# Raw Bass two-layer GNN kernel: dense pass over all nodes, then a sorted-edge pass with segmented scans, neighbour tables and indirect gathers and scatters

A Trainium2 kernel in raw Bass, reviewed for correctness before it was run.

## The reference

~~~python
import numpy as np
import jax
import jax.numpy as jnp
def _softmax(x, axis=-1):
    return jax.nn.softmax(x, axis=axis)
def _gelu(x):
    return jax.nn.gelu(x, approximate=True)
def _silu(x):
    return jax.nn.silu(x)
def _sigmoid(x):
    return jax.nn.sigmoid(x)
def _layernorm(x, axis=-1, eps=1e-05):
    m = jnp.mean(x, axis=axis, keepdims=True)
    v = jnp.var(x, axis=axis, keepdims=True)
    return (x - m) / jnp.sqrt(v + eps)
def _scatter_add(tgt, idx, src, axis=0):
    return tgt.at[idx].add(src)
def _segment_sum(src, seg, n):
    return jax.ops.segment_sum(src, seg, n)
kernel_name = 'mk_gnn_preln_d2_gnn_r64_2385e5'
def setup_inputs(seed: int=0):
    np.random.seed(seed)
    _w = jnp.asarray
    def _rec_inputs():
        import jax
        import jax.numpy as jnp
        _gk = jax.random.key(seed)
        x = -0.0001006 + 1 * jax.random.normal(jax.random.fold_in(_gk, 1), (50000, 96), jnp.float32)
        src = jax.random.randint(jax.random.fold_in(_gk, 2), (12500,), 0, 50000, jnp.int32)
        dst = jax.random.randint(jax.random.fold_in(_gk, 3), (12500,), 0, 50000, jnp.int32)
        _o = jnp.argsort(dst, stable=True)
        src = src[_o]
        dst = dst[_o]
        edge_attr_96 = 5.93493e-05 + 1.00006 * jax.random.normal(jax.random.fold_in(_gk, 12), (12500, 96), jnp.float32)
        return (x, src, dst, edge_attr_96)
    x, src, dst, edge_attr_96 = _rec_inputs()
    def _L0_gnn_setup():
        import jax, jax.numpy as jnp
        import numpy as np
        N_NODES = 50000
        N_EDGES = 12500
        H_FEATS = 96
        N_LAYERS = 3
        def _sage_conv(x, src, dst, W_self, W_neigh, b):
            msg = x[src]
            s = jax.ops.segment_sum(msg, dst, num_segments=N_NODES)
            deg = jax.ops.segment_sum(jnp.ones(src.shape, x.dtype), dst, num_segments=N_NODES)
            h_neigh = s / jnp.maximum(deg, 1.0)[:, None]
            return x @ W_self.T + b + h_neigh @ W_neigh.T
        key = jax.random.key(seed)
        k1, k2, k3, k4, k5 = jax.random.split(key, 5)
        in_feat = jax.random.normal(k1, (N_NODES, H_FEATS), dtype=jnp.float32)
        src = jax.random.randint(k2, (N_EDGES,), 0, N_NODES, dtype=jnp.int64)
        dst = jax.random.randint(k3, (N_EDGES,), 0, N_NODES, dtype=jnp.int64)
        scale = 1.0 / np.sqrt(H_FEATS)
        W_self = jax.random.uniform(k4, (H_FEATS, H_FEATS), jnp.float32, -scale, scale)
        W_neigh = jax.random.uniform(k5, (H_FEATS, H_FEATS), jnp.float32, -scale, scale)
        b = jnp.zeros((H_FEATS,), jnp.float32)
        return {'in_feat': in_feat, 'src': src, 'dst': dst, 'W_self': W_self, 'W_neigh': W_neigh, 'b': b}
    _L0_gnn_all = _L0_gnn_setup()
    _L0_gnn_in = {k: v for k, v in _L0_gnn_all.items() if k in ('W_self', 'W_neigh', 'b')}
    del _L0_gnn_all
    def _L1_gnn_setup():
        import jax, jax.numpy as jnp
        import numpy as np
        N_NODES = 50000
        N_EDGES = 12500
        NIN = 96
        NOUT = 96
        key = jax.random.key(seed)
        ks = jax.random.split(key, 10)
        s = 1.0 / np.sqrt(NIN)
        so = 1.0 / np.sqrt(NOUT)
        return {'x': jax.random.normal(ks[0], (N_NODES, NIN), dtype=jnp.float32), 'edge_index': jax.random.randint(ks[1], (2, N_EDGES), 0, N_NODES, dtype=jnp.int64), 'edge_attr': jax.random.normal(ks[2], (N_EDGES, NIN), dtype=jnp.float32), 'W_edge': jax.random.uniform(ks[3], (NIN, NIN), jnp.float32, -s, s), 'b_edge': jax.random.uniform(ks[4], (NIN,), jnp.float32, -s, s), 'eps': jnp.zeros((), dtype=jnp.float32), 'W1': jax.random.uniform(ks[5], (NOUT, NIN), jnp.float32, -s, s), 'b1': jax.random.uniform(ks[6], (NOUT,), jnp.float32, -s, s), 'W2': jax.random.uniform(ks[7], (NOUT, NOUT), jnp.float32, -so, so), 'b2': jax.random.uniform(ks[8], (NOUT,), jnp.float32, -so, so)}
    _L1_gnn_all = _L1_gnn_setup()
    _L1_gnn_in = {k: v for k, v in _L1_gnn_all.items() if k in ('W_edge', 'b_edge', 'eps', 'W1', 'b1', 'W2', 'b2')}
    del _L1_gnn_all
    return {'x': x, 'src': src, 'dst': dst, 'edge_attr_96': edge_attr_96, 'L0_gnn_W_self': _L0_gnn_in['W_self'], 'L0_gnn_W_neigh': _L0_gnn_in['W_neigh'], 'L0_gnn_b': _L0_gnn_in['b'], 'L1_gnn_W_edge': _L1_gnn_in['W_edge'], 'L1_gnn_b_edge': _L1_gnn_in['b_edge'], 'L1_gnn_eps': _L1_gnn_in['eps'], 'L1_gnn_W1': _L1_gnn_in['W1'], 'L1_gnn_b1': _L1_gnn_in['b1'], 'L1_gnn_W2': _L1_gnn_in['W2'], 'L1_gnn_b2': _L1_gnn_in['b2']}
def reference(x, src, dst, edge_attr_96, L0_gnn_W_self, L0_gnn_W_neigh, L0_gnn_b, L1_gnn_W_edge, L1_gnn_b_edge, L1_gnn_eps, L1_gnn_W1, L1_gnn_b1, L1_gnn_W2, L1_gnn_b2):
    import jax
    import jax.numpy as jnp
    def _L0_gnn_ref(in_feat, src, dst, W_self, W_neigh, b):
        import jax, jax.numpy as jnp
        import numpy as np
        N_NODES = 50000
        N_EDGES = 12500
        H_FEATS = 96
        N_LAYERS = 3
        def _sage_conv(x, src, dst, W_self, W_neigh, b):
            msg = x[src]
            s = jax.ops.segment_sum(msg, dst, num_segments=N_NODES)
            deg = jax.ops.segment_sum(jnp.ones(src.shape, x.dtype), dst, num_segments=N_NODES)
            h_neigh = s / jnp.maximum(deg, 1.0)[:, None]
            return x @ W_self.T + b + h_neigh @ W_neigh.T
        h = in_feat
        for i in range(N_LAYERS):
            h = _sage_conv(h, src, dst, W_self, W_neigh, b)
            if i < N_LAYERS - 1:
                h = jax.nn.relu(h)
        return h
    def _L1_gnn_ref(x, edge_index, edge_attr, W_edge, b_edge, eps, W1, b1, W2, b2):
        import jax, jax.numpy as jnp
        import numpy as np
        N_NODES = 50000
        N_EDGES = 12500
        NIN = 96
        NOUT = 96
        ea = edge_attr @ W_edge.T + b_edge
        src, dst = (edge_index[0], edge_index[1])
        msg = jax.nn.relu(x[src] + ea)
        aggr = jax.ops.segment_sum(msg, dst, num_segments=N_NODES)
        h = (1.0 + eps) * x + aggr
        h = jax.nn.relu(h @ W1.T + b1)
        return h @ W2.T + b2
    edge_index = jnp.stack([src, dst])
    h = jnp.maximum(_layernorm(x, axis=-1), 0.0)
    x = x + _L0_gnn_ref(h, src, dst, L0_gnn_W_self, L0_gnn_W_neigh, L0_gnn_b)
    h = jnp.maximum(_layernorm(x, axis=-1), 0.0)
    x = x + _L1_gnn_ref(h, edge_index, edge_attr_96, L1_gnn_W_edge, L1_gnn_b_edge, L1_gnn_eps, L1_gnn_W1, L1_gnn_b1, L1_gnn_W2, L1_gnn_b2)
    return x
_drawn_inputs = setup_inputs
def setup_inputs(seed=0):
    import zlib
    import numpy as np
    out = dict(_drawn_inputs(seed))
    spreads = {'L0_gnn_b': (0.0, 0.1)}
    factors = {'L1_gnn_b_edge': 8.0}
    for name, (base, spread) in spreads.items():
        noise = np.random.default_rng([zlib.crc32(name.encode()), seed]).standard_normal(out[name].shape)
        drawn = base * np.exp(spread * noise) if base else spread * noise
        out[name] = jnp.asarray(drawn.astype(out[name].dtype))
    for name, factor in factors.items():
        out[name] = (out[name] * factor).astype(out[name].dtype)
    return out
~~~

## The kernel

A first version; none has passed the check yet.

The kernel computes both residual layers for all 50000 nodes as if no node had neighbours, in 40 software-pipelined pairs of tiles. It then recomputes the 12500 edge slots (padded to 12800): source and destination rows are gathered, segment sums become scans masked by `same`, and per-layer neighbour means are kept in DRAM tables that a node-to-slot map indexes. The last stage forms the edge messages and the MLP and scatters the row at each segment's end over the dense result. Hand-written semaphores, with counts kept by `Tally`, order the five engines and the DMAs.

~~~python
from collections import Counter
from contextlib import ExitStack, contextmanager
import numpy as np
import concourse.bass as bass
from concourse import mybir
N_NODES = 50000
N_EDGES = 12500
H = 96
LN_EPS = 1e-5
P = 128
HALF = 5
UNIT = 2 * HALF
COLS = HALF * P
K1 = H + 1
PAIRS = -(-N_NODES // (UNIT * P))
ROWS = N_NODES // (P * UNIT) * UNIT
SLOTS = -(-N_EDGES // (UNIT * P)) * UNIT * P
ETILES = SLOTS // P
EUNITS = ETILES // UNIT
CHUNKS = 2 * EUNITS
FULL_ROWS = N_EDGES // P
REST = N_EDGES - FULL_ROWS * P
MAP_ROWS = 80
BIG = 1 << 17
f32, bf16, i32 = mybir.dt.float32, mybir.dt.bfloat16, mybir.dt.int32
ALU = mybir.AluOpType
ACT = mybir.ActivationFunctionType
class Tally:
    def __init__(self):
        self.base, self.now, self.per, self.i = Counter(), Counter(), {}, None
    def at(self, name, k=1):
        fixed = self.base[name] + self.now[name] + k
        if self.i is None or not self.per.get(name):
            return fixed
        return self.i * self.per[name] + fixed
    def take(self, name, n=1):
        value = self.at(name)
        self.now[name] += n
        return value
    @contextmanager
    def loop(self, engine, times, per):
        self.base.update(self.now)
        self.now.clear()
        with engine.Fori(0, times) as i:
            self.i, self.per = i, per
            yield i
            for name, n in self.now.items():
                assert n == per.get(name, 0), (name, n, per.get(name))
        self.i, self.per = None, {}
        self.now.clear()
        for name, n in per.items():
            self.base[name] += n * times
LN_TICKS = 15
RSQRT_BITS = float(0x5F3759DF - (1 << 22) - (1 << 30))
NODES_TWICE = {"F0": 6, "F1": 6, "F2": 8, "N0": 4, "N1": 4, "z1": 2, "z2": 2}
def build(nc, x, src, dst, edge_attr, w_self, w_neigh, b_self, w_edge, b_edge, eps, w1, b1, w2, b2, out):
    slot_of_node = nc.dram_tensor("slot_of_node", (N_NODES, 1), i32, kind="Internal").ap()
    x_slots = nc.dram_tensor("x_slots", (2 * EUNITS, P, UNIT * H), f32, kind="Internal").ap()
    table = [nc.dram_tensor(f"neigh_table{l}", (SLOTS, H), f32, kind="Internal").ap() for l in range(3)]
    edge_rows = nc.dram_tensor("edge_rows", (SLOTS, H), f32, kind="Internal").ap()
    with ExitStack() as ctx:
        def sb(name, shape, dt=f32):
            return ctx.enter_context(nc.sbuf_tensor(name, shape, dt))
        def sem(name):
            return ctx.enter_context(nc.semaphore(name))
        ident = sb("ident", [P, P])
        w_raw = sb("w_raw", [H, 5, H])
        WS = sb("WS", [K1, K1])
        WN = sb("WN", [K1, K1])
        WE = sb("WE", [K1, H])
        W1 = sb("W1", [K1, H])
        W1S = sb("W1S", [K1, H])
        W2 = sb("W2", [K1, H])
        eps1 = sb("eps1", [P, 1])
        rows_i = sb("rows_i", [ETILES, 3, P], i32)
        rows_f = sb("rows_f", [ETILES, 3, P])
        cont = sb("cont", [ETILES, P])
        x_idx = sb("x_idx", [P, 2 * ETILES], i32)
        end_idx = sb("end_idx", [P, ETILES, 2], i32)
        q_idx = sb("q_idx", [P, ETILES], i32)
        big = sb("big", [MAP_ROWS, N_NODES // MAP_ROWS], i32)
        iring = sb("iring", [P, 2, UNIT], i32)
        ering = sb("ering", [P, 2, UNIT, 2], i32)
        qring = sb("qring", [P, 2, UNIT], i32)
        xn = sb("xn", [P, 2, UNIT, H])
        x1n = sb("x1n", [P, 2, UNIT, H])
        z1 = sb("z1", [P, UNIT, K1])
        z2 = sb("z2", [P, UNIT, K1])
        ha = sb("ha", [K1, COLS])
        hb = sb("hb", [K1, COLS])
        ga = sb("ga", [K1, COLS])
        gb = sb("gb", [K1, COLS])
        state = sb("state", [K1, 2 * SLOTS])
        same = sb("same", [K1, SLOTS], bf16)
        xg = sb("xg", [P, 2, UNIT, H])
        G = sb("G", [P, 2, HALF, H])
        T = sb("T", [P, 2, HALF, H])
        S = sb("S", [K1, 2, COLS])
        rdeg = sb("rdeg", [P, ETILES])
        er = sb("er", [P, HALF, H])
        st = sb("st", [P, UNIT, 6])
        mean = sb("mean", [P, UNIT])
        diff = sb("diff", [P, UNIT])
        var = sb("var", [P, UNIT])
        rstd = sb("rstd", [P, UNIT])
        F = {f"F{k}": ctx.enter_context(nc.psum_tensor(f"F{k}", [P, 1024], f32)) for k in range(3)}
        Nb = {f"N{k}": ctx.enter_context(nc.psum_tensor(f"N{k}", [P, 512], f32)) for k in range(2)}
        full = {k: sem(f"{k}_full") for k in (*F, *Nb)}
        done = {k: sem(f"{k}_done") for k in (*F, *Nb)}
        z_full = {k: sem(f"{k}_full") for k in ("z1", "z2")}
        ln_tick = sem("ln_tick")
        x_in = [sem(f"x_in{u}") for u in range(2)]
        y_out = [sem(f"y_out{u}") for u in range(2)]
        xg_in = [sem(f"xg_in{u}") for u in range(2)]
        xg_out = [sem(f"xg_out{u}") for u in range(2)]
        zg_full = sem("zg_full")
        idx_copied = sem("idx_copied")
        map_in = [sem(f"map_in{u}") for u in range(2)]
        q_in = [sem(f"q_in{u}") for u in range(2)]
        q_copied = sem("q_copied")
        pool_order = sem("pool_order")
        g_zero = [sem(f"g_zero{u}") for u in range(2)]
        g_in = [sem(f"g_in{u}") for u in range(2)]
        scanned = sem("scanned")
        deg_done = sem("deg_done")
        t_full = sem("t_full")
        t_out = [sem(f"t_out{u}") for u in range(2)]
        loaded_w = sem("loaded_w")
        loaded_b = sem("loaded_b")
        loaded_rows = sem("loaded_rows")
        loaded_dst = sem("loaded_dst")
        consts_pool = sem("consts_pool")
        consts_dve = sem("consts_dve")
        weights_t = sem("weights_t")
        weights_sb = sem("weights_sb")
        rows_ready = sem("rows_ready")
        rows_t = sem("rows_t")
        idx_ready = sem("idx_ready")
        same_ready = sem("same_ready")
        dve_prep = sem("dve_prep")
        map_cleared = sem("map_cleared")
        edges_copied = sem("edges_copied")
        e_in = [sem(f"e_in{u}") for u in range(2)]
        state_copied = sem("state_copied")
        x1_tick = sem("x1_tick")
        h_mixed = sem("h_mixed")
        yo = [sem(f"yo{u}") for u in range(2)]
        def node_rows(t, pair):
            own = t[0:P * ROWS, :].rearrange("(p r) f -> p r f", p=P)
            return own[:, bass.ds(pair * UNIT, UNIT), :]
        def last_rows(t):
            return t[N_NODES - P * UNIT:N_NODES, :].rearrange("(p r) f -> p r f", p=P)
        def slot_rows(t, chunk):
            return t[bass.ds(chunk * COLS, COLS), :].rearrange("(t p) f -> p t f", p=P)
        block = ctx.enter_context(nc.Block())
        @block.sync
        def _(sp):
            t = Tally()
            for n, w in enumerate((w_self, w_neigh, w_edge, w1, w2)):
                sp.dma_start(w_raw[:, n, :], w).then_inc(loaded_w, 16)
            sp.dma_start(xn[:, 0], node_rows(x, 0)).then_inc(x_in[0], 16)
            sp.wait_ge(consts_dve, 1)
            cut = FULL_ROWS * P
            for k, (v, off) in enumerate(((src, 0), (dst, 0), (dst, 1))):
                sp.dma_start(rows_i[0:FULL_ROWS, k, :], v[off:off + cut].rearrange("(t p) -> t p", p=P))\
                    .then_inc(loaded_rows, 16)
                sp.dma_start(rows_i[FULL_ROWS:FULL_ROWS + 1, k, 0:REST - off],
                             v[cut + off:N_EDGES].rearrange("(t p) -> t p", t=1)).then_inc(loaded_rows, 16)
            sp.dma_start(slot_of_node.rearrange("(p r) a -> p (r a)", p=MAP_ROWS), big[:])\
                .then_inc(map_cleared, 16)
            sp.dma_start(xn[:, 1], node_rows(x, 1)).then_inc(x_in[1], 16)
            sp.wait_ge(consts_dve, 3)
            for m, b in ((WS, b_self), (WE, b_edge), (W1, b1), (W1S, b1), (W2, b2)):
                sp.dma_start(m[H:K1, 0:H], b.rearrange("(a f) -> a f", a=1)).then_inc(loaded_b, 16)
            sp.dma_start(eps1[:], eps.rearrange("(a f) -> a f", a=1).broadcast_to([P, 1])).then_inc(loaded_b, 16)
            dst_all = state[:, SLOTS:SLOTS + N_EDGES].bitcast(i32)
            dst_row = dst.rearrange("(a e) -> a e", a=1)
            sp.dma_start(dst_all[0:H, :], dst_row.broadcast_to([H, N_EDGES])).then_inc(loaded_dst, 16)
            sp.dma_start(dst_all[H:K1, :], dst_row).then_inc(loaded_dst, 16)
            sp.dma_start(edge_rows[0:N_EDGES, :].rearrange("(r s) f -> r (s f)", r=4 * 25),
                         edge_attr.rearrange("(r s) f -> r (s f)", r=4 * 25)).then_inc(edges_copied, 16)
            sp.wait_ge(consts_pool, 2)
            pad = SLOTS - N_EDGES
            sp.dma_start(edge_rows[N_EDGES:SLOTS, :].rearrange("(r s) f -> r s f", s=3),
                         G[0:pad // 3, 0, 0:3, :]).then_inc(edges_copied, 16)
            def nodes(pair, u, first, second, load, load_last=False, store_last=False):
                if second:
                    t.take("N0")
                if first:
                    t.take("N1")
                    n = t.take("N0")
                    if load or load_last:
                        sp.wait_ge(done["N0"], n + 1)
                        rows = last_rows(x) if load_last else node_rows(x, pair + 2)
                        sp.dma_start(xn[:, u], rows).then_inc(x_in[u], 16)
                if second:
                    sp.wait_ge(done["N1"], t.take("N1") + 1)
                    if store_last:
                        sp.wait_ge(y_out[0], 16 * (PAIRS // 2))
                        sp.wait_ge(y_out[1], 16 * (PAIRS // 2 - 1))
                    rows = last_rows(out) if store_last else node_rows(out, pair - 1)
                    sp.dma_start(rows, x1n[:, 1 - u]).then_inc(y_out[1 - u], 16)
            t.take("N0")
            nodes(0, 0, True, False, True)
            nodes(1, 1, True, True, True)
            with t.loop(sp, (PAIRS - 6) // 2, {"N0": 4, "N1": 4}) as i:
                for u in range(2):
                    nodes(2 * i + 2 + u, u, True, True, True)
            nodes(PAIRS - 4, 0, True, True, True)
            nodes(PAIRS - 3, 1, True, True, False, load_last=True)
            nodes(PAIRS - 2, 0, True, True, False)
            nodes(PAIRS - 1, 1, True, True, False)
            nodes(PAIRS, 0, False, True, False, store_last=True)
            t2 = Tally()
            with t2.loop(sp, EUNITS, {"u": 1}) as i:
                for u in range(2):
                    sp.wait_ge(xg_in[u], 16 * UNIT * t2.at("u"))
                    sp.dma_start(x_slots[bass.ds(2 * i + u, 1), :, :].rearrange("a p c -> (a p) c"),
                                 xg[:, u].rearrange("p t f -> p (t f)")).then_inc(xg_out[u], 16)
                t2.take("u")
            for l in range(3):
                with t.loop(sp, EUNITS, {"T": 2}) as i:
                    for u in range(2):
                        sp.wait_ge(t_full, t.take("T"))
                        sp.dma_start(slot_rows(table[l], 2 * i + u), T[:, u]).then_inc(t_out[u], 16)
            sp.wait_ge(t_out[0], 16 * 3 * EUNITS)
            sp.wait_ge(t_out[1], 16 * 3 * EUNITS)
            sp.wait_ge(xg_out[0], 16 * EUNITS)
            sp.wait_ge(xg_out[1], 16 * EUNITS)
            sp.wait_ge(edges_copied, 32)
            def last_loads(i, u):
                for k, j in ((0, i), (1, i + EUNITS)):
                    sp.dma_start(xg[:, 0, k * HALF:(k + 1) * HALF, :].rearrange("p t f -> p (t f)"),
                                 x_slots[bass.ds(j, 1), :, u * HALF * H:(u + 1) * HALF * H]
                                 .rearrange("a p c -> (a p) c")).then_inc(e_in[u], 16)
                sp.dma_start(T[:, 0], slot_rows(table[2], 2 * i + u)).then_inc(e_in[u], 16)
                sp.dma_start(er[:], slot_rows(edge_rows, 2 * i + u)).then_inc(e_in[u], 16)
            with t.loop(sp, EUNITS, {"N1": 4}) as i:
                for u in range(2):
                    sp.wait_ge(done["N1"], t.take("N1", 2))
                    last_loads(i, u)
            sp.wait_ge(yo[0], 16 * HALF * EUNITS)
            sp.wait_ge(yo[1], 16 * HALF * EUNITS)
        @block.gpsimd
        def _(pool):
            t = Tally()
            pool.memset(ident[:], 0.0).then_inc(consts_pool, 1)
            pool.memset(G[:], 0.0).then_inc(consts_pool, 1)
            pool.wait_ge(consts_pool, 2)
            pool.affine_select(out=ident[:], in_=ident[:], compare_op=ALU.not_equal, fill=1.0, base=0,
                               pattern=[[-1, P]], channel_multiplier=1).then_inc(consts_pool, 1)
            pool.iota(end_idx[:, :, 1], pattern=[[P, ETILES]], base=0, channel_multiplier=1)\
                .then_inc(consts_pool, 1)
            pool.wait_ge(consts_pool, 4)
            def order():
                pool.sem_inc(pool_order, 1)
            def copy_indices(to, of):
                pool.tensor_copy(to, of).then_inc(idx_copied, 1)
                pool.wait_ge(idx_copied, t.take("copy"))
                order()
            def map_unit(unit, u, first):
                if not first:
                    pool.wait_ge(map_in[u], 16 * UNIT * t.at("map", 0))
                    order()
                copy_indices(ering[:, u], end_idx[:, bass.ds(unit * UNIT, UNIT), :])
                for k in range(UNIT):
                    pool.indirect_dma_start(
                        out=slot_of_node, out_offset=bass.IndirectOffsetOnAxis(ap=ering[:, u, k, 0:1], axis=0),
                        in_=ering[:, u, k, 1:2], in_offset=None, bounds_check=N_NODES - 1,
                        oob_is_err=False).then_inc(map_in[u], 16)
            def map_lookup(unit, u):
                copy_indices(iring[:, u], x_idx[:, bass.ds(unit * UNIT, UNIT)])
                for k in range(UNIT):
                    pool.indirect_dma_start(
                        out=qring[:, u, k:k + 1], out_offset=None, in_=slot_of_node,
                        in_offset=bass.IndirectOffsetOnAxis(ap=iring[:, u, k:k + 1], axis=0),
                        bounds_check=N_NODES - 1, oob_is_err=False).then_inc(q_in[u], 16)
            def rows_unit(unit, u, first):
                if not first:
                    pool.wait_ge(xg_out[u], 16 * t.at("rows", 0))
                    order()
                    pool.wait_ge(zg_full, t.at("zg") - 2)
                    order()
                t.take("zg")
                copy_indices(iring[:, u], x_idx[:, bass.ds(unit * UNIT, UNIT)])
                for k in range(UNIT):
                    pool.indirect_dma_start(
                        out=xg[:, u, k, :], out_offset=None, in_=x,
                        in_offset=bass.IndirectOffsetOnAxis(ap=iring[:, u, k:k + 1], axis=0),
                        bounds_check=N_NODES - 1, oob_is_err=False).then_inc(xg_in[u], 16)
            pool.wait_ge(idx_ready, 3)
            pool.wait_ge(map_cleared, 16)
            map_unit(0, 0, True)
            map_unit(1, 1, True)
            t.take("map")
            with t.loop(pool, EUNITS // 2 - 1, {"copy": 2, "map": 1}) as i:
                for u in range(2):
                    map_unit(2 * i + 2 + u, u, False)
                t.take("map")
            for u in range(2):
                pool.wait_ge(map_in[u], 16 * UNIT * (EUNITS // 2))
            with t.loop(pool, EUNITS // 2, {"copy": 2, "q": 1}) as i:
                for u in range(2):
                    map_lookup(2 * i + u, u)
                for u in range(2):
                    pool.wait_ge(q_in[u], 16 * UNIT * t.at("q"))
                    order()
                    pool.tensor_copy(q_idx[:, bass.ds((2 * i + u) * UNIT, UNIT)], qring[:, u])\
                        .then_inc(q_copied, 1)
                t.take("q")
            rows_unit(0, 0, True)
            rows_unit(1, 1, True)
            t.take("rows")
            with t.loop(pool, EUNITS - 1, {"copy": 2, "rows": 1, "zg": 2}) as i:
                for u in range(2):
                    rows_unit(2 * i + 2 + u, u, False)
                t.take("rows")
            def neighbours(l, i, u):
                pool.wait_ge(g_zero[u], t.at("g"))
                order()
                copy_indices(iring[:, u, 0:HALF], q_idx[:, bass.ds((2 * i + u) * HALF, HALF)])
                for k in range(HALF):
                    pool.indirect_dma_start(
                        out=G[:, u, k, :], out_offset=None, in_=table[l],
                        in_offset=bass.IndirectOffsetOnAxis(ap=iring[:, u, k:k + 1], axis=0),
                        bounds_check=SLOTS - 1, oob_is_err=False).then_inc(g_in[u], 16)
            pool.wait_ge(q_copied, EUNITS)
            for u in range(2):
                pool.wait_ge(xg_in[u], 16 * UNIT * EUNITS)
            pool.wait_ge(edges_copied, 32)
            for l in range(2):
                for u in range(2):
                    pool.wait_ge(t_out[u], 16 * EUNITS * (l + 1))
                with t.loop(pool, EUNITS, {"copy": 2, "g": 1}) as i:
                    for u in range(2):
                        neighbours(l, i, u)
                    t.take("g")
            for u in range(2):
                pool.wait_ge(t_out[u], 16 * EUNITS * 3)
                pool.wait_ge(y_out[u], 16 * (PAIRS // 2))
            t.base["N1"] = 2 * PAIRS
            with t.loop(pool, EUNITS, {"copy": 4, "g": 1, "N1": 4}) as i:
                for u in range(2):
                    neighbours(2, i, u)
                    copy_indices(ering[:, u, 0:HALF], end_idx[:, bass.ds((2 * i + u) * HALF, HALF), :])
                    pool.wait_ge(done["N1"], t.take("N1", 2) + 2)
                    order()
                    for k in range(HALF):
                        pool.indirect_dma_start(
                            out=out, out_offset=bass.IndirectOffsetOnAxis(ap=ering[:, u, k, 0:1], axis=0),
                            in_=x1n[:, u, k, :], in_offset=None, bounds_check=N_NODES - 1,
                            oob_is_err=False).then_inc(yo[u], 16)
                t.take("g")
        @block.tensor
        def _(pe):
            t = Tally()
            def claim(name):
                pe.wait_ge(done[name], t.at(name))
            def fill(name, last):
                last.then_inc(full[name], 1)
                t.take(name)
            def transposes(name, z):
                for k in range(HALF):
                    last = nc.tensor.transpose(F[name][0:z.shape[2], k * P:(k + 1) * P], z[:, k, :], ident[:])
                fill(name, last)
            def wide(name, w, h, rows, more=()):
                for lo, n in ((0, 512), (512, COLS - 512)):
                    tiles = [k for k in range(HALF) if lo <= k * P < lo + n] if more else []
                    last = nc.tensor.matmul(F[name][0:rows, lo:lo + n], w, h[:, lo:lo + n] if not callable(h)
                                            else h(lo, n), start=True, stop=True)
                    for k in tiles:
                        last = nc.tensor.matmul(F[name][0:H, k * P:(k + 1) * P], more[k], ident[:],
                                                start=False, stop=True, skip_group_check=True)
                fill(name, last)
            def tall(name, h, w, width):
                for k in range(HALF):
                    last = nc.tensor.matmul(Nb[name][:, k * width:(k + 1) * width], h[:, k * P:(k + 1) * P], w,
                                            start=True, stop=True)
                fill(name, last)
            pe.wait_ge(consts_pool, 3)
            pe.wait_ge(loaded_w, 16 * 5)
            claim("F0")
            for n in range(5):
                last = nc.tensor.transpose(F["F0"][0:H, n * H:(n + 1) * H], w_raw[:, n, :],
                                           ident[0:H, 0:H])
            fill("F0", last)
            pe.wait_ge(rows_ready, 1)
            claim("N0")
            for k in range(3):
                last = nc.tensor.transpose(Nb["N0"][:, k * ETILES:(k + 1) * ETILES], rows_f[:, k, :],
                                           ident[0:ETILES, 0:ETILES])
            fill("N0", last)
            pe.wait_ge(weights_sb, 1)
            pe.wait_ge(loaded_b, 16 * 6)
            pe.wait_ge(consts_dve, 3)
            def nodes(first, second):
                if first:
                    pe.wait_ge(z_full["z1"], t.take("z1"))
                    claim("F0")
                    transposes("F0", z1[:, 0:HALF, :])
                    claim("F1")
                    transposes("F1", z1[:, HALF:UNIT, :])
                    claim("F0")
                    wide("F0", WS[:], ha, K1)
                    claim("F1")
                    wide("F1", WS[:], hb, K1)
                if second:
                    pe.wait_ge(z_full["z2"], t.take("z2"))
                    claim("F2")
                    transposes("F2", z2[:, 0:HALF, :])
                if first:
                    claim("F0")
                    wide("F0", WS[:], ha, K1)
                if second:
                    claim("F2")
                    wide("F2", W1S[:], ga, H)
                if first:
                    claim("F1")
                    wide("F1", WS[:], hb, K1)
                if second:
                    claim("F2")
                    transposes("F2", z2[:, HALF:UNIT, :])
                    claim("N0")
                    tall("N0", ga, W2[:], H)
                if first:
                    claim("F0")
                    claim("N1")
                    tall("N1", ha, WS[:, 0:H], H)
                if second:
                    claim("F2")
                    wide("F2", W1S[:], gb, H)
                if first:
                    claim("F1")
                    claim("N0")
                    tall("N0", hb, WS[:, 0:H], H)
                if second:
                    claim("F2")
                    claim("N1")
                    tall("N1", gb, W2[:], H)
            nodes(True, False)
            with t.loop(pe, (PAIRS - 2) // 2, NODES_TWICE):
                nodes(True, True)
                nodes(True, True)
            nodes(True, True)
            nodes(False, True)
            with t.loop(pe, EUNITS, {"F2": 4, "zg": 2}):
                for u in range(2):
                    pe.wait_ge(zg_full, t.take("zg"))
                    for half in range(2):
                        claim("F2")
                        transposes("F2", z1[:, half * HALF:(half + 1) * HALF, :])
            for l in range(3):
                def columns(side, c):
                    return lambda lo, n: state[:, bass.ds(side * SLOTS + c * COLS + lo, n)]
                pe.wait_ge(done["F2"], t.at("F2", 0) + 1)
                with t.loop(pe, EUNITS, {"F0": 2 * (l > 0), "N0": 2, "F1": 2 * (l < 2), "scan": 2, "T": 2,
                                         "g": int(l > 0)}) as i:
                    for u in range(2):
                        c = 2 * i + u
                        if l:
                            pe.wait_ge(g_in[u], 16 * HALF * t.at("g"))
                            claim("F0")
                            wide("F0", WS[:], columns(0, c), K1, [G[:, u, k, :] for k in range(HALF)])
                        pe.wait_ge(scanned, t.take("scan"))
                        claim("N0")
                        tall("N0", S[:, u], WN[:], K1)
                        if l < 2:
                            pe.wait_ge(t_full, t.take("T"))
                            claim("F1")
                            wide("F1", WS[:], columns(1, c), K1, [T[:, u, k, :] for k in range(HALF)])
                        else:
                            t.take("T")
                    t.take("g", int(l > 0))
            with t.loop(pe, EUNITS, {"F0": 2, "F1": 4, "F2": 4, "N0": 2, "N1": 4, "z2": 2, "hc": 2, "mix": 2,
                                     "e": 1}) as i:
                for u in range(2):
                    pe.wait_ge(state_copied, t.take("hc"))
                    claim("N0")
                    tall("N0", ha, WS[:, 0:H], H)
                    claim("N1")
                    tall("N1", hb, WS[:, 0:H], H)
                    pe.wait_ge(e_in[u], 16 * 4 * t.at("e"))
                    claim("F2")
                    transposes("F2", er[:, :, :])
                    pe.wait_ge(z_full["z2"], t.take("z2"))
                    claim("F0")
                    transposes("F0", z2[:, 0:HALF, :])
                    claim("F1")
                    transposes("F1", z2[:, HALF:UNIT, :])
                    claim("F2")
                    pe.wait_ge(done["F0"], t.at("F0"))
                    for lo, n in ((0, 512), (512, COLS - 512)):
                        nc.tensor.matmul(F["F2"][0:H, lo:lo + n], WE[:], ga[:, lo:lo + n], start=True, stop=False)
                        last = nc.tensor.matmul(F["F2"][0:H, lo:lo + n], ident[0:H, 0:H], ha[0:H, lo:lo + n],
                                                start=False, stop=True)
                    fill("F2", last)
                    pe.wait_ge(h_mixed, t.take("mix"))
                    claim("F1")
                    wide("F1", W1[:], gb, H)
                    claim("F1")
                    claim("N1")
                    tall("N1", gb, W2[:], H)
                t.take("e")
        @block.scalar
        def _(act):
            t = Tally()
            for name in F:
                act.sem_inc(done[name], 1)
            def drain(name, to, rows, relu=True):
                act.wait_ge(full[name], t.take(name))
                nc.scalar.activation(to, F[name][0:rows, 0:COLS], ACT.Relu if relu else ACT.Copy)\
                    .then_inc(done[name], 1)
            act.wait_ge(full["F0"], t.take("F0"))
            act.wait_ge(consts_dve, 3)
            for n, (m, w) in enumerate(((WS, 0), (WN, 1), (WE, 2), (W1, 3), (W2, 4))):
                last = nc.scalar.activation(m[0:H, 0:H], F["F0"][0:H, w * H:(w + 1) * H], ACT.Copy)
            last = nc.scalar.activation(W1S[0:H, :], F["F0"][0:H, 3 * H:4 * H], ACT.Copy)
            last.then_inc(done["F0"], 1)
            def nodes(first, second):
                if first:
                    drain("F0", ha[:], K1)
                    drain("F1", hb[:], K1)
                    drain("F0", ha[:], K1)
                    drain("F1", hb[:], K1)
                if second:
                    drain("F2", ga[:], K1)
                if first:
                    drain("F0", ha[:], K1)
                if second:
                    drain("F2", ga[0:H, :], H)
                if first:
                    drain("F1", hb[:], K1)
                if second:
                    drain("F2", gb[:], K1)
                    drain("F2", gb[0:H, :], H)
            nodes(True, False)
            with t.loop(act, (PAIRS - 2) // 2, {"F0": 6, "F1": 6, "F2": 8}):
                nodes(True, True)
                nodes(True, True)
            nodes(True, True)
            nodes(False, True)
            with t.loop(act, EUNITS, {"F2": 4}) as i:
                for k in range(4):
                    if k == 0:
                        act.wait_ge(same_ready, 1)
                    drain("F2", state[:, bass.ds((4 * i + k) * COLS, COLS)], K1)
            for l in range(3):
                with t.loop(act, EUNITS, {"F0": 2 * (l > 0), "F1": 2 * (l < 2)}) as i:
                    for u in range(2):
                        c = 2 * i + u
                        if l:
                            drain("F0", state[:, bass.ds(c * COLS, COLS)], K1)
                        if l < 2:
                            drain("F1", state[:, bass.ds(SLOTS + c * COLS, COLS)], K1)
            act.wait_ge(done["F0"], t.at("F0", 0) + 1)
            act.wait_ge(done["F1"], t.at("F1", 0) + 1)
            t.base["N1"] = 2 * PAIRS
            with t.loop(act, EUNITS, {"F0": 2, "F1": 4, "F2": 4, "N1": 4}) as i:
                for u in range(2):
                    c = 2 * i + u
                    act.wait_ge(done["N1"], t.take("N1", 2))
                    nc.scalar.activation(ha[:], state[:, bass.ds(c * COLS, COLS)], ACT.Copy)
                    nc.scalar.activation(hb[:], state[:, bass.ds(SLOTS + c * COLS, COLS)], ACT.Copy)\
                        .then_inc(state_copied, 1)
                    drain("F2", ga[0:H, :], H, relu=False)
                    drain("F0", ha[:], K1)
                    drain("F1", hb[:], K1)
                    drain("F2", ga[0:H, :], H)
                    drain("F1", gb[0:H, :], H)
        @block.vector
        def _(dve):
            t = Tally()
            for name in Nb:
                dve.sem_inc(done[name], 1)
            for u in range(2):
                dve.sem_inc(g_zero[u], 1)
            nc.vector.memset(rows_i[:, 0, :], 0)
            nc.vector.memset(rows_i[:, 1, :], BIG)
            nc.vector.memset(rows_i[:, 2, :], -1)
            nc.vector.memset(big[:], BIG).then_inc(consts_dve, 1)
            nc.vector.memset(WN[:], 0.0)
            nc.vector.memset(S[:], 0.0)
            nc.vector.memset(z1[:], 1.0)
            nc.vector.memset(z2[:], 1.0)
            nc.vector.memset(ga[:], 1.0)
            nc.vector.memset(gb[:], 1.0)
            nc.vector.memset(WS[:], 0.0)
            nc.vector.memset(same[:], 0.0).then_inc(consts_dve, 1)
            dve.wait_ge(consts_dve, 2)
            nc.vector.memset(WN[H:K1, H:K1], 1.0)
            nc.vector.memset(WS[H:K1, H:K1], 1.0).then_inc(consts_dve, 1)
            dve.wait_ge(done["F0"], 2)
            dve.wait_ge(loaded_b, 16 * 6)
            nc.vector.tensor_scalar(eps1[:], eps1[:], 1.0, None, ALU.add).then_inc(dve_prep, 1)
            dve.wait_ge(dve_prep, 1)
            nc.vector.tensor_scalar(W1S[0:H, :], W1S[0:H, :], eps1[0:H, :], None, ALU.mult).then_inc(weights_sb, 1)
            dve.wait_ge(loaded_rows, 16 * 6)
            nc.vector.tensor_copy(rows_f[:, 0, :], rows_i[:, 0, :])
            nc.vector.tensor_scalar(rows_f[:, 1, :], rows_i[:, 1, :], float(N_NODES - 1), None, ALU.min)
            nc.vector.tensor_tensor(cont[:], rows_i[:, 1, :], rows_i[:, 2, :], ALU.is_equal).then_inc(dve_prep, 1)
            dve.wait_ge(dve_prep, 2)
            nc.vector.tensor_scalar(cont[:], cont[:], float(BIG), None, ALU.mult).then_inc(dve_prep, 1)
            dve.wait_ge(dve_prep, 3)
            nc.vector.tensor_tensor(rows_f[:, 2, :], cont[:], rows_i[:, 1, :], ALU.add).then_inc(rows_ready, 1)
            dve.wait_ge(full["N0"], t.take("N0"))
            dve.wait_ge(consts_pool, 4)
            idx_t = Nb["N0"]
            nc.vector.tensor_copy(x_idx[:, 0:ETILES], idx_t[:, 0:ETILES]).then_inc(idx_ready, 1)
            nc.vector.tensor_copy(x_idx[:, ETILES:2 * ETILES], idx_t[:, ETILES:2 * ETILES]).then_inc(idx_ready, 1)
            nc.vector.tensor_copy(end_idx[:, :, 0], idx_t[:, 2 * ETILES:3 * ETILES]).then_inc(idx_ready, 1)
            dve.wait_ge(idx_ready, 3)
            dve.sem_inc(done["N0"], 1)
            dve.wait_ge(loaded_dst, 32)
            dst_all = state[:, SLOTS:SLOTS + N_EDGES].bitcast(i32)
            nc.vector.tensor_tensor(same[:, 1:N_EDGES], dst_all[:, 1:N_EDGES], dst_all[:, 0:N_EDGES - 1],
                                    ALU.is_equal).then_inc(same_ready, 1)
            def tick(last):
                last.then_inc(ln_tick, 1)
                dve.wait_ge(ln_tick, t.take("ln"))
            def layernorm(rows, z):
                for k in range(UNIT):
                    last = nc.vector.bn_stats(st[:, k, :], rows[:, k, :])
                tick(last)
                nc.vector.tensor_tensor(mean[:], st[:, :, 1], st[:, :, 4], ALU.add)
                nc.vector.tensor_tensor(diff[:], st[:, :, 1], st[:, :, 4], ALU.subtract)
                tick(nc.vector.tensor_tensor(var[:], st[:, :, 2], st[:, :, 5], ALU.add))
                nc.vector.tensor_scalar(mean[:], mean[:], 0.5, None, ALU.mult)
                tick(nc.vector.scalar_tensor_tensor(out=diff[:], in0=diff[:], scalar=-0.125, in1=diff[:],
                                                    op0=ALU.mult, op1=ALU.mult))
                tick(nc.vector.scalar_tensor_tensor(out=var[:], in0=var[:], scalar=-0.5 / H, in1=diff[:],
                                                    op0=ALU.mult, op1=ALU.add))
                tick(nc.vector.tensor_scalar(var[:], var[:], -0.5 * LN_EPS, None, ALU.add))
                tick(nc.vector.tensor_scalar(rstd[:].bitcast(i32), var[:].bitcast(i32), -0.5, RSQRT_BITS,
                                             ALU.mult, ALU.add))
                for _ in range(3):
                    tick(nc.vector.tensor_tensor(diff[:], var[:], rstd[:], ALU.mult))
                    tick(nc.vector.tensor_tensor(diff[:], diff[:], rstd[:], ALU.mult))
                    tick(nc.vector.scalar_tensor_tensor(out=rstd[:], in0=diff[:], scalar=1.5, in1=rstd[:],
                                                        op0=ALU.add, op1=ALU.mult))
                for k in range(UNIT):
                    last = nc.vector.tensor_scalar(z[:, k, 0:H], rows[:, k, :], mean[:, k:k + 1],
                                                   rstd[:, k:k + 1], ALU.subtract, ALU.mult)
                return last
            def add_rows(name, to, rows):
                dve.wait_ge(full[name], t.take(name))
                nc.vector.tensor_tensor(to, rows, Nb[name][:, 0:HALF * H].rearrange("p (t f) -> p t f", f=H),
                                        ALU.add).then_inc(done[name], 1)
            lo, hi = slice(0, HALF), slice(HALF, UNIT)
            def nodes(u, first, second, ahead, reused=True):
                if second:
                    dve.wait_ge(done["N0"], t.at("N0", 0) + 1)
                    layernorm(x1n[:, 1 - u], z2).then_inc(z_full["z2"], 1)
                if ahead:
                    dve.wait_ge(x_in[1 - u], 16 * t.take(f"x_in{1 - u}"))
                    dve.wait_ge(full["F1"], t.at("F1"))
                    layernorm(xn[:, 1 - u], z1).then_inc(z_full["z1"], 1)
                if first:
                    t.take("F1", 3)
                if second:
                    t.take("F2", 4)
                    add_rows("N0", x1n[:, 1 - u, lo], x1n[:, 1 - u, lo])
                if first:
                    if reused:
                        dve.wait_ge(y_out[u], 16 * t.at(f"y{u}", 0))
                    t.take(f"y{u}")
                    add_rows("N1", x1n[:, u, lo], xn[:, u, lo])
                    add_rows("N0", x1n[:, u, hi], xn[:, u, hi])
                if second:
                    add_rows("N1", x1n[:, 1 - u, hi], x1n[:, 1 - u, hi])
            dve.wait_ge(x_in[0], 16)
            t.take("x_in0")
            layernorm(xn[:, 0], z1).then_inc(z_full["z1"], 1)
            nodes(0, True, False, True, reused=False)
            nodes(1, True, True, True, reused=False)
            with t.loop(dve, (PAIRS - 4) // 2, {"F1": 6, "F2": 8, "N0": 4, "N1": 4, "ln": 4 * LN_TICKS,
                                                "x_in0": 1, "x_in1": 1, "y0": 1, "y1": 1}):
                nodes(0, True, True, True)
                nodes(1, True, True, True)
            nodes(0, True, True, True)
            nodes(1, True, True, False)
            nodes(0, False, True, False)
            with t.loop(dve, EUNITS, {"ln": 2 * LN_TICKS, "rows": 1, "F2": 4}):
                for u in range(2):
                    dve.wait_ge(xg_in[u], 16 * UNIT * t.at("rows"))
                    dve.wait_ge(full["F2"], t.at("F2", 0))
                    t.take("F2", 2)
                    layernorm(xg[:, u], z1).then_inc(zg_full, 1)
                t.take("rows")
            def scan(c, u, data):
                if not (isinstance(c, int) and c == 0):
                    dve.wait_ge(scanned, t.at("scan", 0))
                nc.vector.tensor_tensor_scan(S[:, u], same[:, bass.ds(c * COLS, COLS)], data,
                                             S[:, 1 - u, COLS - 1:COLS], ALU.mult, ALU.add)\
                    .then_inc(scanned, 1)
                t.take("scan")
            dve.wait_ge(same_ready, 1)
            dve.wait_ge(done["F2"], t.at("F2", 0) + 1)
            def messages(l, c, u, first):
                if l:
                    dve.wait_ge(done["F0"], t.take("F0") + 1)
                scan(c, u, state[:, bass.ds(c * COLS, COLS)])
                if l:
                    nc.vector.memset(G[:, u], 0.0).then_inc(g_zero[u], 1)
                dve.wait_ge(full["N0"], t.take("N0"))
                sums = Nb["N0"][:, 0:HALF * K1].rearrange("p (t f) -> p t f", f=K1)
                if l == 0:
                    nc.vector.reciprocal(rdeg[:, bass.ds(c * HALF, HALF)], sums[:, :, H]).then_inc(deg_done, 1)
                    dve.wait_ge(deg_done, t.take("deg"))
                if not first:
                    dve.wait_ge(t_out[u], 16 * t.at("t_out", 0))
                    dve.wait_ge(full["F1"], t.at("F1", 0) - 1)
                t.take("F1", int(l < 2))
                nc.vector.tensor_tensor(T[:, u], sums[:, :, 0:H],
                                        rdeg[:, bass.ds(c * HALF, HALF)].unsqueeze(2).broadcast_to([P, HALF, H]),
                                        ALU.mult).then_inc(t_full, 1)
                dve.wait_ge(t_full, t.take("T"))
                dve.sem_inc(done["N0"], 1)
            t.take("F0")
            t.take("F0", 3 * PAIRS)
            for l in range(3):
                per = {"scan": 2, "N0": 2, "T": 2, "t_out": 1, "deg": 2 * (l == 0), "F1": 2 * (l < 2),
                       "F0": 2 * (l > 0), "g": 0}
                start = 0
                if l == 0:
                    for u in range(2):
                        messages(l, u, u, True)
                    t.take("t_out")
                    start = 1
                with t.loop(dve, EUNITS - start, per) as i:
                    for u in range(2):
                        messages(l, 2 * i + 2 * start + u, u, False)
                    t.take("t_out")
            dve.wait_ge(y_out[0], 16 * (PAIRS // 2))
            dve.wait_ge(y_out[1], 16 * (PAIRS // 2))
            def last(c, u, first):
                dve.wait_ge(e_in[u], 16 * 4 * t.at("e"))
                add_rows("N0", xg[:, 0, lo], xg[:, 0, lo])
                add_rows("N1", xg[:, 0, hi], xg[:, 0, hi])
                dve.wait_ge(done["N1"], t.at("N1", 0) + 1)
                dve.wait_ge(g_in[u], 16 * HALF * (2 * EUNITS + t.at("e")))
                nc.vector.tensor_tensor(xg[:, 0, lo], xg[:, 0, lo], G[:, u], ALU.add)
                nc.vector.tensor_tensor(xg[:, 0, hi], xg[:, 0, hi], T[:, 0], ALU.add).then_inc(x1_tick, 1)
                dve.wait_ge(x1_tick, t.take("x1"))
                nc.vector.memset(G[:, u], 0.0).then_inc(g_zero[u], 1)
                layernorm(xg[:, 0], z2).then_inc(z_full["z2"], 1)
                dve.wait_ge(done["F2"], t.take("F2", 2) + 2)
                scan_rows(c, u)
                dve.wait_ge(done["F1"], t.take("F1", 2) + 1)
                dve.wait_ge(scanned, t.at("scan", 0))
                nc.vector.scalar_tensor_tensor(out=gb[0:H, :], in0=hb[0:H, :], scalar=eps1[0:H, :],
                                               in1=S[0:H, u], op0=ALU.mult, op1=ALU.add).then_inc(h_mixed, 1)
                if not first:
                    dve.wait_ge(yo[u], 16 * HALF * t.at("e", 0))
                add_rows("N1", x1n[:, u, lo], xg[:, 0, hi])
            def scan_rows(c, u):
                dve.wait_ge(scanned, t.at("scan", 0))
                nc.vector.tensor_tensor_scan(S[0:H, u], same[0:H, bass.ds(c * COLS, COLS)], ga[0:H, :],
                                             S[0:H, 1 - u, COLS - 1:COLS], ALU.mult, ALU.add)\
                    .then_inc(scanned, 1)
                t.take("scan")
            per = {"e": 1, "N0": 2, "N1": 4, "x1": 2, "ln": 2 * LN_TICKS, "F2": 4, "F1": 4, "scan": 2}
            for u in range(2):
                last(u, u, True)
            t.take("e")
            with t.loop(dve, EUNITS - 1, per) as i:
                for u in range(2):
                    last(2 * i + 2 + u, u, False)
                t.take("e")
_INS = ["x", "src", "dst", "edge_attr_96", "L0_gnn_W_self", "L0_gnn_W_neigh", "L0_gnn_b", "L1_gnn_W_edge",
        "L1_gnn_b_edge", "L1_gnn_eps", "L1_gnn_W1", "L1_gnn_b1", "L1_gnn_W2", "L1_gnn_b2"]
def kernel(**inputs):
    import concourse.bacc as bacc
    from concourse.bass_utils import run_bass_kernel_spmd
    nc = bacc.Bacc("TRN2", target_bir_lowering=False, num_devices=1)
    arrays, args = {}, []
    for name in _INS:
        a = np.ascontiguousarray(inputs[name])
        if a.ndim == 0:
            a = a.reshape(1)
        arrays["in_" + name] = a
        args.append(nc.dram_tensor("in_" + name, a.shape, mybir.dt.from_np(a.dtype), kind="ExternalInput").ap())
    out = nc.dram_tensor("out", (N_NODES, H), f32, kind="ExternalOutput").ap()
    (x, src, dst, edge_attr, w_self, w_neigh, b, w_edge, b_edge, eps, w1, b1, w2, b2) = args
    build(nc, x, src, dst, edge_attr, w_self, w_neigh, b, w_edge, b_edge, eps, w1, b1, w2, b2, out)
    return run_bass_kernel_spmd(nc, [arrays], core_ids=[0]).results[0]["out"]
~~~

## The check

The check is the build for the chip, then a run in the instruction-level simulator with its race detector on. The run must end, and the outputs must be finite and agree with the reference within bounds. The ways it can end:

A. it passes
B. a data race: two accesses to the same memory (SBUF, PSUM or DRAM) that nothing orders, a PSUM bank conflict among them
C. a semaphore race: a wait that different increments can meet, or an increment or clear that is not ordered with a wait and can change what the wait sees
D. deadlock or hang: instructions wait on each other for ever, whether the build finds the cycle, the simulator stops, or the run times out
E. NaN or inf turns up in an output or on the way
F. wrong values: finite, but they differ from the reference by more than the check allows
G. a read of memory that was never written or still holds another tile's data, or an access out of bounds
H. the build refuses the kernel: no space, an operand or instruction that the hardware rules do not allow, or a check of the builder such as low-precision accumulation
I. the chip stops the program with an error

## The review, before the run

**Capacity.** SBUF comes to about 193 KiB per partition against about 208 usable. PSUM is 3×2 banks for F plus 2 for N, so 8. Every matmul piece stays in one bank: 512+128 wide, 5×96=480 and 5×97=485 tall.

**PSUM handshakes.** `claim` waits for `done` ≥ fills+1 and `drain` waits for `full` ≥ n. PE and ACT visit F0, F1 and F2 in the same order in every phase.
- F0 has 1+120 fills before the edge layers. DVE's `t.take("F0", 3 * PAIRS)` matches.
- F1 has 120, then 160. F2 has 160, then 200.
- N0 has 81, then 141. N1 has 80, matching `t.base["N1"] = 2 * PAIRS`.
- The 15 layernorm ticks match `LN_TICKS`.

**Dense pass.**
- `xn[u]` is reloaded after `done["N0"]`. `x1n[u]` is reused after `y_out[u]`.
- `z1` is rewritten after the first F1 fill of the pair. `z2` is rewritten after `full["N1"]`.
- The overlapping `last_rows` store waits for 20 and 19 earlier stores.

**Edge layers.**
- `T` is guarded by `t_out` and PE order. At l=2 the F1 wait stops at 159, but `full["N0"]` covers fill 160.
- `S` is guarded by `scanned` and `full["N0"]`.
- `G` is guarded by `g_zero`: 1+10+10 increments meet the final loop's first wait of 21.
- Table reads wait for all 160·(l+1) of `t_out`.

**Initialisation and indices.**
- Padding has src 0, dst clipped to 49999, and end index BIG, which is dropped.
- `slot_of_node` is cleared, `G` is zeroed, and `edge_rows` has its 300 pad rows written.
- The ones row survives through `WS[96,96]=1`; padding has degree 1 through the ones column of `z1`, a zero `same` and `WN[96,96]=1`.

**Numerics.** The negative half-variance bit trick reduces to 0x5F3759DF − bits/2, followed by three Newton steps. Indices stay below 2^24. Residuals, biases and the (1+eps) scaling agree with the reference.

**DMA semaphores.** Where several DMAs share a semaphore, waits are for the full outstanding total (160 for map, lookup and rows; 80 for `g_in` and `yo`; 64 for `e_in`). No partial wait was found. Scatter targets are unique, because each node has one segment end.

**Index rings, the least trusted place.** Each indirect DMA takes offsets from `iring` or `ering`, which Pool refills every second unit.
- In the map phase the refill of `ering[:, u]` follows `pool.wait_ge(map_in[u], ...)`.
- Lookups wait for `q_in`. Row gathers wait for `xg_out`, which follows `xg_in`.
- `neighbours` waits for `g_zero[u]`, which DVE raises only after `g_in[u]` has been consumed.

The final loop differs. It runs `copy_indices(ering[:, u, 0:HALF], ...)` before `pool.wait_ge(done["N1"], ...)`, and Pool never waits for `yo[u]`.

Take chunk 0, u=0. Its five scatters read `ering[:, 0, k, 0:1]` and raise `yo[0]` to 80. Pool then handles chunk 1, waiting for `g_zero[1]`, `idx_copied` and `done["N1"]` ≥ 85. At chunk 2 it waits for `g_zero[0]` ≥ 22, then overwrites `ering[:, 0]`.

That `g_zero[0]` increment came from the `G` memset inside `last(0)`, before chunk 0's scatter was issued. `last(1)` waits for `e_in[1]` and `g_in[1]`, and in its looped form for `yo[1]`, but never for `yo[0]`. The first `yo[0]` wait is DVE's in `last(2)`, just before the final `add_rows`, and Pool's copy does not depend on it.

So nothing orders the scatters' offset reads before the overwrite. The DMA page of the Trainium skill gives the completion semaphore as the ordering an author has. `pool_order` is incremented but never waited on.

One escape remains: if the checker charges offset reads to Pool at issue, Pool's program order and the intervening `idx_copied` wait would cover them. The scattered data `x1n[:, u]` is safe, because DVE waits for `yo[u]`.

No wait cycle was found between Pool's final waits and DVE's `last`.

Chances: A 27%, B 50%, C 3%, D 4%, E 2%, F 5%, G 3%, H 5%, I 1%.

Forecast: B.

## The result

The version passed the check.

## Why

The check passed, so its race detector found every pair of accesses it models ordered and the outputs stayed within bounds. No earlier try and no run with a part left out is shown. The causes below are therefore read from the code.

**The offset ring in the last loop.** Pool refills `ering[:, u, 0:HALF]` every second chunk and has no wait on `yo[u]`. What remains is Pool's own order and its waits on DVE, `done["N1"]` ≥ 85 before chunk 1's scatters among them. Between chunk 0's five scatters and the refill at chunk 2, Pool runs three index copies: two for chunk 1 and the `iring` copy of chunk 2. After each it executes `pool.wait_ge(idx_copied, t.take("copy"))`.

If the offsets are read while Pool builds the descriptors, each of those waits shows that Pool is past the scatters, and the refill is ordered after those reads. The Trainium skill's page "DMA: Bandwidth & Descriptors" has the Pool cores compute the descriptors of such a DMA before the DMA engines drain them, which fits.

**The scattered data.** `x1n[:, u]` is read by the DMA engines themselves, so it needs completion. It has that in `dve.wait_ge(yo[u], 16 * HALF * t.at("e", 0))`, ahead of the last `add_rows`.

**Dense stores against the scatter.** Both write `out`. Pool first waits for `y_out[u]` ≥ 320, which is twenty stores on each semaphore. The overlapping final store waits for 320 and 304, all the stores before it. Without the 320 wait on `y_out[0]`, the final store would be unordered against the store just before it, which writes some of the same rows. The other waits are backed by DVE's own: DVE waits for 304 on `y_out[1]` before it rewrites `x1n[:, 1]` for the last pair, and for 320 on both before the `done["N1"]` increments that let Pool scatter.

**`G`.** The `g_zero[u]` increments number 1 + 10 + 10 before the last loop. Its first wait there is 21 and its second is 22. The second needs the memset in `last`, which follows `g_in[u]` ≥ 80·21 and the add that reads `G`. The memset also supplies the zero for a source node without incoming edges, whose lookup gives `BIG` and is dropped by the bounds check. Without it, an earlier chunk's row would be added.

**Accumulation.** In `wide`, the 512-column piece starts its bank, and the four `start=False` products add into that same bank before the second piece starts the next one. The `tall` products share a bank, but none of them accumulates, so clearing the written-bits loses nothing.

**Prefix rows.** Scan rows before a segment's end hold partial sums, and so do the table rows made from them. `end_idx` sends those slots past `N_NODES`, so neither the map nor `out` ever points at one. Slot 83 of the partial tile, `rows_i[97, 2, 83]`, keeps the -1 of its memset, so the last edge counts as an end.

**Not settled.** The code does not show what `pool_order` is for; it is incremented and never waited on. Whether adding a Pool wait on `yo[u]` would change anything was not run.

## On a chip

A simulator pass does not show that the chip finishes reading `ering` offsets before Pool refills them. By the Trainium skill's page "GPSIMD Engine Reference", each Pool core goes on to the next instruction once its own share is done, and an instruction completes only when all eight cores have finished. The `idx_copied` waits should therefore cover the refill if the descriptor-building cores read the offsets; a chip run is not shown (not run).

## The review in hindsight

The step that went wrong is "So nothing orders the scatters' offset reads before the overwrite." It looked for a direct wait on `yo[0]` and took that as the only ordering, passing over what DVE's wait on `g_in[1]` shows of scatters issued earlier on Pool's queue. The missing `yo[u]` wait on Pool was traced correctly. The conclusion did not follow from it, because chunk 1's gathers are issued from Pool after chunk 0's scatters, and DVE waits for them on `g_in[1]` before the `done["N1"]` increment that Pool waits for ahead of chunk 1's scatters.

The review also wrote down an alternative: "if the checker charges offset reads to Pool at issue, Pool's program order and the intervening `idx_copied` wait would cover them." It left 27% for a pass and did not pursue the point. The three `pool.wait_ge(idx_copied, t.take("copy"))` between a scatter and the refill of its ring could have been counted before any run. `x1n`, which the DMA engines read, is guarded directly by `yo[u]`.

The remaining counts in the review, on PSUM hand-offs, `g_zero`, `y_out` and the grouped DMA semaphores, agree with the pass.

## What to carry to other kernels

For an indirect DMA issued from Pool, check both the offset operand and the data operand. Before either buffer is reused, look for a wait on the DMA's completion semaphore or, as here, on that of a later DMA that Pool issued on the same queue, direct or through another engine's signal. Here Pool's wait on `done["N1"]`, which follows DVE's `g_in` wait for later gathers, was likely enough for the simulator's check; no chip run is shown, so where this is in doubt, wait for the DMA's own completion semaphore too. When a completion wait is missing, first ask whether a wait that the overwriting engine has passed, or one that another engine passed before signalling it, already shows the DMA complete.
